# A change to a kernel

A Trainium2 kernel in raw Bass. Each change is traced through the code before it is run; then its result is given, and at the end why.

## The inputs

From the reference program:

~~~python
kernel_name = 'mk_decoder_postln_d2_seqx_r8_ca2f4a'
~~~

The reference program's inputs, by name, type and shape:

~~~text
x: float32 [4, 512, 128]
ctx_1024: float32 [4, 154, 128]
mask_Bx1xS2_if1: int32 [4, 1, 154]
mask_1x1xSxS2_ik0: int32 [1, 1, 512, 154]
L0_attn_qkv_w: float32 [384, 128]
L0_attn_qkv_b: float32 [384]
L0_attn_out_w: float32 [128, 128]
L0_attn_out_b: float32 [128]
L0_xattn_Wq: float32 [128, 128]
L0_xattn_bq: float32 [128]
L0_xattn_Wkv: float32 [128, 256]
L0_xattn_bkv: float32 [256]
L0_xattn_Wout: float32 [128, 128]
L0_xattn_bout: float32 [128]
L0_ffn_gamma_x: float32 [128]
L0_ffn_gamma_slot: float32 [128]
L0_ffn_slot_embeds: float32 [8, 64, 128]
L0_ffn_w1: float32 [128, 512]
L0_ffn_w2: float32 [512, 128]
L1_attn_Wq: float32 [128, 1024]
L1_attn_bq: float32 [1024]
L1_attn_Wk: float32 [128, 1024]
L1_attn_bk: float32 [1024]
L1_attn_Wv: float32 [128, 1024]
L1_attn_bv: float32 [1024]
L1_attn_Wproj: float32 [1024, 128]
L1_attn_bproj: float32 [128]
L1_attn_wq_feat: float32 [64, 32]
L1_attn_wk_feat: float32 [64, 32]
L1_xattn_Wq: float32 [128, 128]
L1_xattn_bq: float32 [128]
L1_xattn_Wk: float32 [128, 128]
L1_xattn_bk: float32 [128]
L1_xattn_Wv: float32 [128, 128]
L1_xattn_bv: float32 [128]
L1_xattn_Wo: float32 [128, 128]
L1_xattn_bo: float32 [128]
L1_ffn_in_proj_w: float32 [4, 384, 128]
L1_ffn_in_proj_b: float32 [4, 384]
L1_ffn_out_proj_w: float32 [4, 128, 128]
L1_ffn_out_proj_b: float32 [4, 128]
L1_ffn_ln1_w: float32 [4, 128]
L1_ffn_ln1_b: float32 [4, 128]
L1_ffn_lin1_w: float32 [4, 512, 128]
L1_ffn_lin1_b: float32 [4, 512]
L1_ffn_lin2_w: float32 [4, 128, 512]
L1_ffn_lin2_b: float32 [4, 128]
L1_ffn_ln2_w: float32 [4, 128]
L1_ffn_ln2_b: float32 [4, 128]
L1_ffn_gate_w: float32 [4, 128]
L1_ffn_gate_b: float32 [4]
~~~

## The kernel

This version passes the check below. Parts that the changes do not touch are left out, as marked.

~~~python
from contextlib import ExitStack
import concourse.bass as bass
from concourse import mybir
F32 = mybir.dt.float32
F16 = mybir.dt.float16
I32 = mybir.dt.int32
U32 = mybir.dt.uint32
ALU = mybir.AluOpType
ACT = mybir.ActivationFunctionType
AX = mybir.AxisListType
B, S, D = 4, 512, 128
H, DH = 16, 8
NG, GH = 4, 4
P = 128
# ... lines 15 to 23 stand in the diff
BIG = 60000.0
FH = 16
FD, FF = 64, 32
# ... lines 27 to 37 left out
class Attention:
    def __init__(self, name, kind, before, nk, wq, wk, wv, wo, bq, bk, bv, scale):
        self.name, self.kind, self.nk, self.before = name, kind, nk, before
        self.self_keys = kind in ("causal", "self")
        self.has_max = kind != "causal"
# ... lines 43 to 47 left out
        self.bq, self.bk, self.bv, self.scale, self.k_scale = bq, bk, bv, scale, 1.0
# ... lines 49 to 65 left out
    def place_select(self, i):
        if not self.has_max:
            return at(f"{self.name} select", 0.2 + 0.1 * i)
        return at(f"{self.name} select", 0.4 + 0.3 * i) if i < 2 else at(f"{self.name} max", 0.1 * i - 0.15)
# ... lines 70 to 79 left out
        for _, what, n in self.start():
# ... lines 81 to 83 left out
        for G in range(NG):
            for tile in range(self.tiles):
                steps = [("max", n) for n in self.steps_beside(G, tile)]
                out += steps[0:1] + [("select", i) for i in self.select_beside(G, tile)]
                out += [("score", G * self.tiles + tile)] + steps[1:]
                out += [("out", G - 1)] if self.follows("out", G, tile) else []
                out += [("turn", G + 1)] if self.has_max and self.follows("turn", G, tile) else []
        return out + [("out", NG - 1)]
    def bank_of(self, what, n):
        return self.order.index((what, n)) % 3
    def bank_before(self, what, n):
        p = self.order.index((what, n))
# ... lines 96 to 118 stand in the diff
        plan.extend([(f"norm x1 {s}", 7.4), (f"mlp {s}", 9), (f"norm y {s}", 9.6)])
    plan.extend([("norm 6", 6.2), ("store", 1)])
    starts = [sum(length for _, length in plan[:i]) for i in range(len(plan))]
# ... lines 122 to 124 left out
def at(phase, part=0.0):
    start, length = TIMELINE[phase]
    return start + length * part
# ... lines 128 to 138 left out
class Stream:
    def __init__(self, n, sb, psum, sem):
# ... lines 141 to 147 left out
        self.var = sb(name("var"), [P, 11, NT])
        self.rstd = sb(name("rstd"), [P, 11, NT])
# ... lines 150 to 156 stand in the diff
        self.o_sb = sb(name("o_sb"), [P, 2, S])
# ... lines 158 to 164 stand in the diff
        self.heads_T = sb(name("heads_T"), [P, S])
        self.xn = sb(name("xn"), [P, NT, D + 1])
        self.xn_T = sb(name("xn_T"), [P, S])
# ... lines 168 to 184 left out
        self.gw = sb(name("gw"), [P, 2])
        self.q_full, self.k_full = self.hid[:, 0, :], self.hid[:, 1, :]
# ... lines 187 to 194 stand in the diff
        self.den, self.dinv = self.o_sb[0:FH, 0, :], self.o_sb[0:FH, 1, :]
        self.slots, self.slots_T = self.heads, self.heads_T
        self.kx, self.kx_T = self.heads, self.heads_T
        self.proc, self.z, self.x1 = self.heads_1, self.heads, self.heads
        self.nm_row = self.hid[0:2, 0, :].bitcast(F16).rearrange("p (w s) -> p w s", w=2)
# ... lines 200 to 202 left out
        self.p = psum(name("psum"), [P, 4, S])
        self.bank = [self.p[:, k, :] for k in range(4)]
        self.bank16 = [self.p[:, k, :].bitcast(F16) for k in range(4)]
        self.y = self.p[:, 3, :].rearrange("p (t d) -> p t d", t=NT)
# ... lines 207 to 218 stand in the diff
        self.normed = sig("normed")
        self.max_scored, self.reduced, self.m_parts_ready = sig("max_scored"), sig("reduced"), sig("m_parts_ready")
        self.m_turned, self.m_rows = sig("m_turned"), sig("m_rows")
        self.mix_normed, self.logits, self.logits_max = sig("mix_normed"), sig("logits"), sig("logits_max")
# ... lines 223 to 236 left out
def build(nc, t):
    with ExitStack() as ctx:
        def sb(name, shape, dt=F32):
            return ctx.enter_context(nc.sbuf_tensor(name, shape, dt))
# ... lines 241 to 243 left out
        def sem(name):
            sems.append(ctx.enter_context(nc.semaphore(name)))
# ... lines 246 to 257 stand in the diff
        half = sb("half", [P, NT])
        cols = sb("cols", [P, 6])
        cols_s = sb("cols_s", [P, 6])
        rows = sb("rows", [P, 9, D])
# ... lines 262 to 275 left out
        bias_q = sb("bias_q", [P, NT, SKP], F16)
        bias_kq = sb("bias_kq", [P, 2, S], F16)
        squares = sb("squares", [P, D])
        load_f, load_w, load_c, setup = sem("load_f"), sem("load_w"), sem("load_c"), sem("setup")
        composed, composed_out = sem("composed"), sem("composed_out")
        dve_step = sem("dve_step")
        streams = [Stream(n, sb, psum, sem) for n in range(2)]
# ... lines 283 to 290 stand in the diff
            .rearrange("p (t k) -> p t k", t=NT)
        mask_kq = s1.pt[:, 1, 2:4, :].bitcast(I32)
        def attentions(w):
            out = []
            head_scale = DH ** -0.5
            out.append(Attention("lin", "causal", [], S, w_a[:, 0, :], w_a[:, 1, :], w_a[:, 2, :], w_a[:, 3, :],
                                 cols_s[:, 0:1], cols_s[:, 1:2], rows[:, 0, :], LSCALE))
            out[-1].k_scale = LSCALE
            out.append(Attention("cross 0", "cross_key", out[:], SKP, w_a[:, 4, :], w_a[:, 5, :], w_a[:, 6, :], w_a[:, 7, :],
                                 cols_s[:, 2:3], cols[:, 3:4], rows[:, 2, :], head_scale))
            out.append(Attention("cross 1", "cross_full", out[:], SKP, w_a[:, 8, :], w_a[:, 9, :], w_a[:, 10, :],
                                 w_a[:, 11, :], cols_s[:, 4:5], cols[:, 5:6], rows[:, 4, :], head_scale))
            for s in range(TOPK):
                out.append(Attention(f"expert {s}", "self", out[:], S, w.ew[:, 0:D], w.ew[:, D:2 * D],
                                     w.ew[:, 2 * D:3 * D], w.ew[:, EO:EO + D], w.ebq[:, s:s + 1],
                                     w.ew[:, EIN - 1:EIN], w.er[:, 0, :], head_scale))
                out[-1].expert = s
            return out
        with nc.Block() as block:
            @block.sync
            def _(sp):
# ... lines 312 to 327 stand in the diff
                                 (slot_raw[:, :, :], t["slots"]),
                                 (gate_w[:, :], t["gate_w"]), (gate_b[:, :], t["gate_b"])):
                    sp.dma_start(dst, src).then_inc(load_w, 16)
                sp.wait_ge(setup, 1)
                sp.dma_start(mask_q[:, :, 0:SK], t["mask_q"]).then_inc(load_w, 16)
                sp.dma_start(mask_kq[:, 0, :], t["mask_kq"][0:P]).then_inc(load_w, 16)
                sp.dma_start(mask_kq[0:SK - P, 1, :], t["mask_kq"][P:SK]).then_inc(load_w, 16)
            @block.vector
            def _(dve):
                step = [0]
                def link(ins):
                    step[0] += 1
                    ins.then_inc(dve_step, 1)
                    dve.wait_ge(dve_step, step[0])
                nc.vector.memset(mask_kq[:, 1, :], 0)
                nc.vector.memset(mask_q[:, :, :], 0).then_inc(setup, 1)
                nc.vector.memset(ones[:, :], 1.0)
# ... lines 345 to 350 stand in the diff
                    nc.vector.memset(w.proc[:, :, D:D + 1], 1.0)
# ... lines 352 to 366 left out
                nc.vector.tensor_scalar(s0.var[:, 0, :], s0.var[:, 0, :], 1e-24, None, ALU.max).then_inc(s0.var_ready, 1)
                dve.wait_ge(s0.rstd_ready, 1)
# ... lines 369 to 379 left out
                nc.vector.tensor_copy(slot_T[:, :], s1.bank[1]).then_inc(composed_out, 1)
# ... lines 381 to 386 left out
            def _(pool):
                pool.wait_ge(s0.var_ready, 1)
                nc.gpsimd.tensor_tensor(s0.rstd[:, 0, :], s0.var[:, 0, :], half[:, :], ALU.pow).then_inc(s0.rstd_ready, 1)
            @block.tensor
            def _(pe):
# ... lines 392 to 394 left out
                for h in range(FH):
                    G, g = divmod(h, GH)
                    out = slice(h * FF, (h + 1) * FF)
                    mm(s0.bank[0][:, out], wq_t[:, h, :], feat[:, 0, :], start=True, stop=True)
                    mm(s0.bank[1][:, out], wk_t[:, h, :], feat[:, 1, :], start=True, stop=True)
                    mm(s0.bank[2][:, out], bias_rep[:, h, :], feat[:, 1, :], start=True, stop=True)
# ... lines 401 to 407 stand in the diff
                last.then_inc(composed, 1)
                pe.wait_ge(composed_out, 1)
                for h in range(FH):
                    last = mm(s0.bank[h // 4][:, (h % 4) * D:(h % 4 + 1) * D], wv_t[:, h, :], wp[:, h, :],
# ... lines 412 to 416 left out
        with nc.Fori(0, B // 2) as b:
            with nc.Block() as block:
# ... lines 419 to 421 left out
                def _(sp):
                    def stream(n, w):
                        one = lambda a: of_batch(a, n)
                        yield -LAG * n
                        sp.dma_start(w.x_T[:, :], one(t["x_T"])).then_inc(w.x_loaded, 16)
                        sp.dma_start(w.x[:, :, 0:D], one(t["x"]).rearrange("(t p) d -> p t d", p=P)).then_inc(w.x_loaded, 16)
                        sp.dma_start(w.mask_k[:, 0:SK], one(t["mask_k"])).then_inc(w.mask_loaded, 16)
                        sp.dma_start(w.c_T[:, 0:SK], one(t["ctx_T"])).then_inc(w.ctx_loaded, 16)
# ... lines 430 to 439 stand in the diff
                            if s == 0:
                                sp.wait_ge(w.g_top, 1)
                            else:
                                sp.wait_ge(w.projected, expert.past("projected") + 3)
                                sp.wait_ge(w.biased, expert.past("biased") + 2)
                            e = sp.value_load(w.idx8[0:1, s:s + 1], min_val=0, max_val=NE - 1)
                            sp.dma_start(w.ew[:, 0:EIN], t["ew"][bass.ds(e, 1)].squeeze(0)[:, 0:EIN]).then_inc(w.e_in, 16)
                            if s:
                                yield at("mlp 0", 1.0)
                                sp.wait_ge(w.e_y2, s)
                            sp.dma_start(w.ew[:, EIN:EWN], t["ew"][bass.ds(e, 1)].squeeze(0)[:, EIN:EWN])\
                                .then_inc(w.e_rest, 16)
                            if s:
                                yield at("norm y 0", 1.0)
                                sp.wait_ge(w.e_done, s)
# ... lines 455 to 457 left out
                        sp.wait_ge(w.x_done, 6)
# ... lines 459 to 461 left out
                    for w in streams:
                        sp.wait_ge(w.stored, 16)
                @block.gpsimd
                def _(pool):
                    def stream(w):
                        npow = [0]
                        def residual(bias, ready, count, src):
                            pool.wait_ge(ready, count)
                            nc.gpsimd.tensor_tensor(w.xb[:, :, :], src, bias.unsqueeze(1).to_broadcast([P, NT, D]),
                                                    ALU.add).then_inc(w.xb_done, 1)
                        def rsqrt():
                            k = npow[0]
                            pool.wait_ge(w.var_ready, k + 1)
# ... lines 475 to 480 stand in the diff
                        yield at("norm 1", 0.3)
# ... lines 482 to 487 stand in the diff
                        yield at("norm 3", 0.8)
                        residual(rows[:, 6, :], w.x_done, 3, x)
                        yield at("norm 4", 0.3)
# ... lines 491 to 496 stand in the diff
                            yield at(f"expert {s} select", 0.5)
# ... lines 498 to 511 left out
                def _(pe):
                    mm, tr = nc.tensor.matmul, nc.tensor.transpose
                    def turn(w, bank, src, name):
# ... lines 515 to 517 left out
                    def attention(w, a):
# ... lines 519 to 521 left out
                        mm(bank[1][:, 0:a.nk], a.wk, src[:, 0:a.nk], start=True, stop=True).then_inc(w.projected, 1)
# ... lines 523 to 531 left out
                        def take_bank(what, n):
                            k, before = a.bank_of(what, n), a.bank_before(what, n)
                            if before is not None:
                                pe.wait_ge(held_until[before[0]], a.past(counted[before[0]]) + before[1] + 1)
                            elif k < 2:
                                pe.wait_ge(w.biased, a.past("biased") + 2)
                            else:
                                pe.wait_ge(w.v_ready, a.past("v_ready") + 1)
                            return k
                        def select_rows(i):
                            G, keys = i // 2, i % 2 == 0
# ... lines 543 to 551 stand in the diff
                                pe.wait_ge(w.stacked, a.past("stacked") + 2 * G + 2)
# ... lines 553 to 574 stand in the diff
                            if tile == 0:
                                if a.has_max:
# ... lines 577 to 600 stand in the diff
                            done = G * a.tiles + min(GH * (kt + 1), a.tiles)
                            if a.has_max:
                                pe.wait_ge(w.weighted, a.past("weighted") + done)
                            else:
                                pe.wait_ge(w.diagonal, a.past("diagonal") + done)
                            if kt == 0 and G:
                                pe.wait_ge(w.o_out, a.past("o_out") + G)
                            if u == 0:
                                pe.wait_ge(w.v_ready, a.past("v_ready") + 1)
# ... lines 610 to 612 left out
                            for g in range(GH):
                                k0, k1 = (32 * g, 32 * g + 32) if rest else (0, P)
                                lo = kt * P if a.kind == "causal" else 0
# ... lines 616 to 620 left out
                        def turn_outputs(G):
                            k = take_bank("out", G)
                            pe.wait_ge(w.o_out, a.past("o_out") + G + 1)
# ... lines 624 to 656 left out
                                if a.has_max and a.follows("turn", G, tile):
# ... lines 658 to 663 left out
                        pe.wait_ge(w.normed, a.past("normed") + NG)
# ... lines 665 to 676 left out
                    def stream(w):
                        lin, cross0, cross1, *experts = attentions(w)
                        bank = w.bank
                        yield at("lin select")
                        pe.wait_ge(w.x_loaded, 32)
                        yield from attention(w, lin)
# ... lines 683 to 689 stand in the diff
                        pe.wait_ge(w.mix_normed, 1)
                        turn(w, bank[0], w.xn, "xn")
# ... lines 692 to 708 left out
                        for j in range(NT):
                            yield at("weights", j / (2 * NT))
                            pe.wait_ge(w.logits_max, NT + 2 + j)
                            mm(bank[j], scale_rows[:, :], w.nm_row[:, 0, :], start=False, stop=True,
                               skip_group_check=True).then_inc(w.rescored, 1)
# ... lines 714 to 717 left out
                        for j in range(NT):
# ... lines 719 to 726 left out
                            mm(bank[k], scale_rows[:, :], w.nm_row[:, 1, :], start=False, stop=True).then_inc(w.rescored, 1)
# ... lines 728 to 846 left out
                def _(act):
                    actv, copy = nc.scalar.activation, nc.scalar.copy
                    def take(w, dst, bank, name):
                        act.wait_ge(w.turned, turn_no(name))
                        copy(dst, bank).then_inc(w.turned_out, 1)
                    def attention(w, a):
                        yield at(f"{a.name} select")
                        act.wait_ge(w.projected, a.past("projected") + 1)
                        actv(w.k_full[:, 0:a.nk], w.bank[1][:, 0:a.nk], ACT.Identity, bias=a.bk,
                             scale=a.k_scale).then_inc(w.biased, 1)
                        act.wait_ge(w.projected, a.past("projected") + 2)
                        if a.expert is not None:
                            act.wait_ge(w.e_bias, a.expert + 1)
                        actv(w.q_full, w.bank[0], ACT.Identity, bias=a.bq, scale=a.scale).then_inc(w.biased, 1)
# ... lines 861 to 881 stand in the diff
                            if a.kind == "causal":
                                lo = tile // GH * P
                                copy(w.pt[:, u % 2, g, lo:S], bank[:, lo:S]).then_inc(w.weighted, 1)
                            else:
                                actv(w.pt[:, u % 2, g, :], bank, ACT.Exp).then_inc(w.weighted, 1)
                        def outputs(G):
                            act.wait_ge(w.pv_done, a.past("pv_done") + (G + 1) * a.units)
                            if G >= 2:
                                act.wait_ge(w.o_turned, a.past("o_turned") + G - 1)
                            copy(w.o_sb[:, G % 2, :], w.bank[3]).then_inc(w.o_out, 1)
# ... lines 892 to 908 left out
                    def stream(w):
# ... lines 910 to 916 left out
                        def rows_out(which):
                            act.wait_ge(w.rows_turned, which + 1)
                            copy(w.nm_row[:, which, :], w.bank16[0][0:2, 0:S]).then_inc(w.rows_out, 1)
# ... lines 920 to 960 left out
                        actv(w.gexp[0:1, 4:6], w.gdiff[0:1, 4:6], ACT.Exp).then_inc(w.g_exp, 1)
# ... lines 962 to 972 left out
                def _(dve):
                    V = nc.vector
                    step = [0]
                    def link(ins):
                        step[0] += 1
                        ins.then_inc(dve_step, 1)
                        dve.wait_ge(dve_step, step[0])
                    def attention(w, a):
                        for i, (full, hi, lo, n) in enumerate(((w.k_full, w.k_hi, w.k_lo, a.nk),
                                                               (w.q_full, w.q_hi, w.q_lo, S))):
                            yield at(f"{a.name} select", 0.1 + 0.05 * i)
                            dve.wait_ge(w.biased, a.past("biased") + i + 1)
# ... lines 985 to 987 left out
                            V.tensor_tensor(lo[:, 0:n], full[:, 0:n], hi[:, 0:n], ALU.subtract).then_inc(w.split, 1)
                        yield at(f"{a.name} select", 0.2)
                        dve.wait_ge(w.projected, a.past("projected") + 3)
                        if a.expert is not None:
                            dve.wait_ge(w.e_rest, 32 * (a.expert + 1))
                        V.tensor_tensor(w.v[:, 0:a.units, 0:H * (DH + 1)].rearrange("p k (h c) -> p k h c", h=H)[:, :, :, 0:DH],
                                        w.bank[2][:, 0:a.units * D].rearrange("p (k h d) -> p k h d", k=a.units, h=H),
                                        a.bv.rearrange("p (h d) -> p h d", h=H).unsqueeze(1)
                                        .to_broadcast([P, a.units, H, DH]), ALU.add).then_inc(w.v_ready, 1)
                        if a.expert == 0:
                            yield at("expert 0 select", 0.25)
                            dve.wait_ge(w.g_exp, 1)
                            link(V.reciprocal(w.gsum[0:1, 1:2], w.gsum[0:1, 0:1]))
                            V.tensor_scalar(w.gw1[:, :], w.gexp[0:1, 4:6], w.gsum[0:1, 1:2], None, ALU.mult)\
                                .then_inc(w.g_weights, 1)
# ... lines 1003 to 1016 stand in the diff
                            if a.self_keys:
                                qt, g = i // GH, i % GH
# ... lines 1019 to 1026 stand in the diff
                            dve.wait_ge(w.reduced, a.past("reduced") + (G + 1) * a.msteps)
                            link(V.tensor_scalar(w.m_full[:, :, :], w.neg_max[:, G, :, :], MCAP, 1.0 / MSCALE,
# ... lines 1029 to 1040 stand in the diff
                            dve.wait_ge(w.weighted, a.past("weighted") + G * a.tiles + tile + 1)
                            block_ = w.pt[:, u % 2, g, kt * P:(kt + 1) * P]
                            V.tensor_tensor(block_, block_, causal[:, :], ALU.mult).then_inc(w.diagonal, 1)
                        def normalise(G):
                            dve.wait_ge(w.o_turned, a.past("o_turned") + G + 1)
                            if G >= 2:
                                dve.wait_ge(w.normed, a.past("normed") + G - 1)
# ... lines 1048 to 1050 left out
                                link(V.tensor_scalar(rden, o[:, :, :, DH], 1e-6 * LSCALE ** 2 if a.kind == "causal" else 1e-30,
                                                     None, ALU.max))
# ... lines 1053 to 1056 left out
                            V.tensor_tensor(w.heads[:, :, c:c + GH * DH].rearrange("p t (g d) -> p t g d", g=GH),
                                            o[:, :, :, 0:DH], rden.unsqueeze(3).to_broadcast([P, NT, GH, DH]),
                                            ALU.mult).then_inc(w.normed, 1)
# ... lines 1060 to 1069 left out
                                if tile and a.has_max and a.follows("turn", G, tile - 1):
# ... lines 1071 to 1102 left out
                    def stream(w):
                        lin, cross0, cross1, *experts = attentions(w)
                        npow, nxb = [0], [0]
                        def add_residual(ready, count, phase):
# ... lines 1107 to 1110 left out
                            link(V.tensor_tensor(w.r[:, :, :], w.y, w.xb[:, :, :], ALU.add))
                        def new_x(phase):
                            last = yield from layernorm(w, npow, phase, w.x)
# ... lines 1114 to 1121 stand in the diff
                        yield from attention(w, cross0)
                        yield from add_residual(w.y_ready, 2, "norm 2")
# ... lines 1124 to 1134 left out
                        for which in range(2):
# ... lines 1136 to 1144 left out
                            V.tensor_tensor(w.nm_parts[:, which, :, 1], w.nm_full[:, which, :], w.nm_parts[:, which, :, 0],
                                            ALU.subtract).then_inc(w.logits_max, 1)
# ... lines 1147 to 1198 left out
                        V.tensor_reduce(w.xsum[:, :], w.x_T[:, :], AX.X, ALU.add).then_inc(w.g_sum, 1)
# ... lines 1200 to 1208 left out
                        for s in range(TOPK):
# ... lines 1210 to 1219 left out
                            V.tensor_tensor(w.x1, w.norm, wide(3), ALU.add).then_inc(w.e_x1, 1)
# ... lines 1221 to 1226 left out
                            ins = V.scalar_tensor_tensor(out=out, in0=w.norm, scalar=w.gw[:, s:s + 1], in1=prev,
# ... lines 1228 to 1233 left out
                    by_plan(stream(s0), stream(s1))
            nc.all_engine_barrier()
            nc.gpsimd.sem_clear(range(sems[0].num, sems[-1].num + 1))
# ... lines 1237 to 1270 stand in the diff
    i = {k: np.asarray(a) for k, a in i.items()}
    cut = lambda w: w.reshape(-1, P, w.shape[1]).transpose(1, 0, 2)
    per_head = lambda w: w.reshape(FH, FD, D).transpose(1, 0, 2)
# ... lines 1274 to 1315 left out
~~~

## The check

Each version is built for the chip and then run in the instruction-level simulator with its race detector on. The run must end, and the outputs must be finite and agree with the reference within bounds. A version can fail by a data race, a semaphore race, a deadlock, NaN or inf, wrong values, a read of memory that it has not written, or a refusal by the build. The simulator fills memory that was never written with NaN and refuses most reads of bytes that still belong to an earlier tile. The race detector takes semaphore waits and drains, with what follows from them, as order. Queue order serves between TensorE's matmuls and transposes, except in the row-tile case below; on another engine it does not order a compute instruction's write after an earlier compute instruction's read, whatever the distance. It also counts as data races, when nothing orders them, two engines on one PSUM bank and 32-partition quadrant, reads included; two matmuls from different row tiles of one tiling mode into one bank and quadrant; and two Pool instructions in which different Q7 cores both read or both write the same 16 partitions, the cores being counted from each operand's start partition. A wait on an engine's compute instruction covers its earlier compute instructions. Most reads of SBUF or PSUM bytes last written under another tensor's name are refused, padding included.

## Change 1, to the kernel above

~~~diff
--- before.py
+++ after.py
@@ -15,9 +15,10 @@
 NT = S // P
 SK = 154
 SKP = P + 32
-ST = 3 * GH * DH
-MR = ST + 2 * GH
-MK = MR + 1
+HR = 32
+ST = 3 * DH
+MR = ST + 1
+MK = MR + 2
 LSCALE = 1024.0
 MSCALE = 256.0
 MCAP = 1.6e7
@@ -96,23 +97,19 @@
         return self.order[p - 3] if p >= 3 else None
     def past(self, what):
         return sum(a.counts[what] for a in self.before)
-    def rows(self, with_max):
-        if self.kind == "cross_key":
-            return MK
-        return MR if self.has_max and with_max else ST
 def timeline():
     plan = []
     def attention(name, select, first, group):
         plan.extend([(f"{name} select", select), (f"{name} max", first)])
         plan.extend([(f"{name} group {G}", group) for G in range(NG)])
         plan.append((f"{name} tail", 5))
-    attention("lin", 9, 1, 16)
+    attention("lin", 7, 1, 16)
     plan.append(("norm 1", 6.2))
-    attention("cross 0", 6, 12, 12)
+    attention("cross 0", 5, 10, 10)
     plan.extend([("norm 2", 6.2), ("unit norm", 4.25), ("logits", 16.1), ("weights", 14), ("slots", 6),
                  ("hidden", 6.9), ("processed", 4), ("combine", 5), ("norm 3", 6.2), ("queries", 6), ("keys", 8),
                  ("sums", 4.65), ("scale", 8), ("spread", 6), ("features", 5), ("norm 4", 6.2)])
-    attention("cross 1", 6, 12, 12)
+    attention("cross 1", 5, 10, 10)
     plan.extend([("norm 5", 6.2), ("gate", 6)])
     for s in range(TOPK):
         attention(f"expert {s}", 6, 24.2, 24)
@@ -150,7 +147,8 @@
         self.c_T = sb(name("c_T"), [P, SKP + 96])
         self.mask_k = sb(name("mask_k"), [1, SKP], I32)
         self.bias_k = sb(name("bias_k"), [1, SKP], F16)
-        self.k_st = sb(name("k_st"), [P, NG, GH, S], F16)
+        self.k_st = sb(name("k_st"), [P, NG, S], F16)
+        self.k_rest = sb(name("k_rest"), [P, NG, GH, HR], F16)
         self.q_st = sb(name("q_st"), [P, NG, S], F16)
         self.v = sb(name("v"), [P, NT, H * (DH + 1) + 32 - DH - 1])
         self.pt = sb(name("pt"), [P, 2, GH, S])
@@ -158,7 +156,8 @@
         self.hid = sb(name("hid"), [P, NT, S])
         self.neg_max = sb(name("neg_max"), [P, NG, NT, GH])
         self.m_full = sb(name("m_full"), [P, NT, GH])
-        self.m_parts = sb(name("m_parts"), [P, NT, 2, GH], F16)
+        self.m_parts = sb(name("m_parts"), [P, NT, P], F16)
+        self.m_part = self.m_parts[:, :, :].rearrange("p t (g r) -> p t g r", g=GH)
         self.rden = sb(name("rden"), [P, 2, NT, GH])
         self.heads_1 = sb(name("heads"), [P, NT, D + 1])
         self.heads = self.heads_1[:, :, 0:D]
@@ -187,8 +186,6 @@
         self.q_hi, self.q_lo = [self.hid[:, 2, :].bitcast(F16)[:, i * S:(i + 1) * S] for i in range(2)]
         self.k_hi, self.k_lo = [self.hid[:, 3, :].bitcast(F16)[:, i * S:(i + 1) * S] for i in range(2)]
         self.kp = self.hid
-        self.k_dense = self.pt[:, 1, 0:2, :].rearrange("p a b -> p (a b)").bitcast(F16)\
-            .rearrange("p (g k) -> p g k", g=NG)
         self.disp, self.comb = self.pt[:, 0, :, :], self.pt[:, 1, :, :]
         self.qp, self.qn = self.disp, self.comb
         self.kpre = self.o_sb
@@ -207,12 +204,12 @@
         self.four = self.p[:, 0:2, 0:2 * (D + 1)].rearrange("p a (b d) -> p a b d", b=2)
         sig = lambda what: sem(name(what))
         self.x_loaded, self.ctx_loaded, self.stored = sig("x_loaded"), sig("ctx_loaded"), sig("stored")
-        self.mask_loaded, self.bias_ready, self.bias_placed = sig("mask_loaded"), sig("bias_ready"), sig("bias_placed")
+        self.mask_loaded, self.bias_ready, self.k_spread = sig("mask_loaded"), sig("bias_ready"), sig("k_spread")
         self.x_done, self.xb_done = sig("x_done"), sig("xb_done")
         self.var_ready, self.rstd_ready = sig("var_ready"), sig("rstd_ready")
         self.turned, self.turned_out = sig("turned"), sig("turned_out")
         self.projected, self.biased, self.split = sig("projected"), sig("biased"), sig("split")
-        self.selected, self.stacked, self.k_masked = sig("selected"), sig("stacked"), sig("k_masked")
+        self.selected, self.stacked = sig("selected"), sig("stacked")
         self.v_ready, self.y_ready = sig("v_ready"), sig("y_ready")
         self.scored, self.weighted, self.diagonal = sig("scored"), sig("weighted"), sig("diagonal")
         self.pv_done, self.o_out, self.o_turned = sig("pv_done"), sig("o_out"), sig("o_turned")
@@ -246,12 +243,16 @@
             return sems[-1]
         eye = sb("eye", [P, P])
         causal = sb("causal", [P, P])
-        colmask = sb("colmask", [P, GH])
+        quadmask = sb("quadmask", [P, GH])
+        kq_cols = sb("kq_cols", [P, 2])
+        k_col, q_col = kq_cols[:, 0:1], kq_cols[:, 1:2]
         headmask = sb("headmask", [P, NG, FH])
         eye16 = sb("eye16", [P, P], F16)
         bigeye = sb("bigeye", [P, P], F16)
-        select = sb("select", [P, 2, NG, ST], F16)
-        select_q = sb("select_q", [P, 2, NG, ST], F16)
+        bigrep = sb("bigrep", [HR, P], F16)
+        mask_row = sb("mask_row", [1, P], F16)
+        select = sb("select", [P, 2, NG, P], F16)
+        select_q = sb("select_q", [P, 2, NG, P], F16)
         scale_rows = sb("scale_rows", [2, P], F16)
         headrep = sb("headrep", [FH, NG, P])
         ones = sb("ones", [1, P])
@@ -283,8 +284,7 @@
         s0, s1 = streams
         wq_t, wk_t, wv_t = [a[0:FD].rearrange("p t (a d) -> p (t a) d", d=D)
                             for a in (s0.pt[:, 0, :, :], s0.pt[:, 1, :, :], s0.hid[:, :, :])]
-        wp, bias_rep = [s0.k_st[0:FD, i:i + 2, :, :].rearrange("p a b k -> p (a b k)").bitcast(F32)
-                        .rearrange("p (h d) -> p h d", h=FH) for i in (0, 2)]
+        wp, bias_rep = sb("wp", [FD, FH, D]), sb("bias_rep", [FD, FH, D])
         bias_rep_v = s1.hid[0:FD, 0, :].rearrange("p (h f) -> p h f", h=FH)
         slot_raw = s1.pt[:, 0, 0, :].rearrange("p (t d) -> p t d", t=NT)
         mask_q = s1.pt[:, 1, 0:2, :].rearrange("p a b -> p (a b)").bitcast(I32)[:, 0:NT * SKP]\
@@ -312,16 +312,17 @@
                 for dst, src in ((feat[:, :, :], t["feat"]), (fbias[:, :, :], t["fbias"]), (wq_t[:, :, :], t["wq_t"]),
                                  (wk_t[:, :, :], t["wk_t"]), (wp[:, :, :], t["wp"]), (wv_t[:, :, :], t["wv_t"])):
                     sp.dma_start(dst, src).then_inc(load_f, 16)
+                c32, c16 = 2 * P + GH + NG * FH, 3 * P
                 for dst, src in ((eye[:, :], t["c32"][:, 0:P]),
-                                 (causal[:, :], t["c32"][:, P:2 * P]), (colmask[:, :], t["c32"][:, 2 * P:2 * P + GH]),
-                                 (headmask[:, :, :], t["c32"][:, 2 * P + GH:2 * P + GH + NG * FH]),
+                                 (causal[:, :], t["c32"][:, P:2 * P]), (quadmask[:, :], t["c32"][:, 2 * P:2 * P + GH]),
+                                 (headmask[:, :, :], t["c32"][:, 2 * P + GH:c32]),
+                                 (kq_cols[:, :], t["c32"][:, c32:c32 + 2]),
                                  (headrep[:, :, :], t["headrep"]),
                                  (eye16[:, :], t["c16"][:, 0:P]), (bigeye[:, :], t["c16"][:, P:2 * P]),
-                                 (select[:, :, :, :], t["c16"][:, 2 * P:2 * P + 2 * NG * ST]),
-                                 (select_q[:, :, :, :], t["c16"][:, 2 * P + 2 * NG * ST:]),
-                                 (s0.k_st[ST:MR, :, :, :], t["krows"]), (s1.k_st[ST:MR, :, :, :], t["krows"]),
-                                 (s0.q_st[MR:MK, :, :], t["bigrow"]), (s1.q_st[MR:MK, :, :], t["bigrow"]),
-                                 (scale_rows[:, :], t["scale_rows"])):
+                                 (bigrep[:, :], t["c16"][0:HR, 2 * P:c16]),
+                                 (select[:, :, :, :], t["c16"][:, c16:c16 + 2 * NG * P]),
+                                 (select_q[:, :, :, :], t["c16"][:, c16 + 2 * NG * P:]),
+                                 (mask_row[:, :], t["mask_row"]), (scale_rows[:, :], t["scale_rows"])):
                     sp.dma_start(dst, src).then_inc(load_c, 16)
                 for dst, src in ((cols[:, :], t["cols"]), (rows[:, :, :], t["rows"].partition_broadcast(P)),
                                  (w_a[:, :, :], t["w_a"]), (w1[:, :], t["w1"]), (w2[:, :, :], t["w2"]),
@@ -345,6 +346,7 @@
                 nc.vector.memset(half[:, :], -0.5)
                 for w in streams:
                     nc.vector.memset(w.c_T[:, :], 0.0)
+                    nc.vector.memset(w.m_parts[:, :, :], 0.0)
                     nc.vector.memset(w.mask_k[:, :], 0)
                     nc.vector.memset(w.x[:, :, D:D + 1], 1.0)
                     nc.vector.memset(w.xn[:, :, D:D + 1], 1.0)
@@ -401,7 +403,7 @@
                     mm(s1.bank[0][FF * g:FF * (g + 1), G:G + 1], feat[:, 0, :], fbias[:, 0, h:h + 1], start=True, stop=True)
                     mm(s0.bank[3][FF * g:FF * (g + 1), G * D:(G + 1) * D], bias_rep_v[:, h, :], wp[:, h, :],
                        start=True, stop=True)
-                pe.wait_ge(load_c, 16 * 14)
+                pe.wait_ge(load_c, 16 * 12)
                 pe.wait_ge(setup, 3)
                 for j in range(NT):
                     last = nc.tensor.transpose(s1.bank[1][:, j * P:(j + 1) * P], s0.slots[:, j, :], eye[:, :])
@@ -430,10 +432,6 @@
                         for i in range(1, 4):
                             sp.dma_start(w.c_T[:, P + 32 * i:P + 32 * i + SK - P], one(t["ctx_T"])[:, P:SK])\
                                 .then_inc(w.ctx_loaded, 16)
-                        yield at("lin select", 0.1)
-                        sp.wait_ge(w.bias_ready, 1)
-                        sp.dma_start(w.k_st[MR:MK, :, :, 0:SKP].rearrange("p a b k -> p (a b) k"),
-                                     w.bias_k[:, :].unsqueeze(1).to_broadcast([1, H, SKP])).then_inc(w.bias_placed, 16)
                         expert = attentions(w)[3]
                         for s in range(TOPK):
                             yield at("gate", 0.5) if s == 0 else at("expert 0 select", 1.0)
@@ -475,6 +473,13 @@
                             nc.gpsimd.tensor_tensor(w.rstd[:, k, :], w.var[:, k, :], half[:, :], ALU.pow)\
                                 .then_inc(w.rstd_ready, 1)
                             npow[0] += 1
+                        def spread_rest(a):
+                            pool.wait_ge(w.stacked, a.past("stacked") + 2 * NG)
+                            nc.gpsimd.tensor_tensor(w.k_rest[:, :, :, :],
+                                                    w.k_st[:, :, P:SKP].unsqueeze(2).to_broadcast([P, NG, GH, HR]),
+                                                    quadmask[:, :].unsqueeze(1).unsqueeze(3).to_broadcast([P, NG, GH, HR]),
+                                                    ALU.mult).then_inc(w.k_spread, 1)
+                        _, cross0, cross1, *_ = attentions(w)
                         x = w.x[:, :, 0:D]
                         yield at("lin select")
                         residual(rows[:, 1, :], w.x_loaded, 32, x)
@@ -482,6 +487,8 @@
                         rsqrt()
                         yield at("norm 1", 0.8)
                         residual(rows[:, 3, :], w.x_done, 1, x)
+                        yield at("cross 0 max", 0.9)
+                        spread_rest(cross0)
                         for phase in ("norm 2", "unit norm", "norm 3"):
                             yield at(phase, 0.3)
                             rsqrt()
@@ -491,6 +498,8 @@
                         rsqrt()
                         yield at("norm 4", 0.8)
                         residual(rows[:, 5, :], w.x_done, 4, x)
+                        yield at("cross 1 max", 0.9)
+                        spread_rest(cross1)
                         yield at("norm 5", 0.3)
                         rsqrt()
                         for s in range(TOPK):
@@ -543,9 +552,12 @@
                             if i < 2:
                                 pe.wait_ge(w.split, a.past("split") + i + 1)
                             n, hi, lo, sel = (a.nk, w.k_hi, w.k_lo, select) if keys else (S, w.q_hi, w.q_lo, select_q)
-                            out = bank[take_bank("select", i)][0:ST, 0:n]
+                            out, masked = bank[take_bank("select", i)][:, 0:n], keys and a.kind == "cross_key"
                             mm(out, sel[:, 0, G, :], hi[:, 0:n], start=True, stop=False)
-                            mm(out, sel[:, 1, G, :], lo[:, 0:n], start=False, stop=True).then_inc(w.selected, 1)
+                            last = mm(out, sel[:, 1, G, :], lo[:, 0:n], start=False, stop=not masked)
+                            if masked:
+                                last = mm(out, mask_row[:, :], w.bias_k[:, :], start=False, stop=True)
+                            last.then_inc(w.selected, 1)
                         def max_step(n):
                             G, i = divmod(n, a.msteps)
                             if i == 0:
@@ -553,22 +565,25 @@
                             out = bank[take_bank("max", n)]
                             if a.self_keys:
                                 qt, g = i // GH, i % GH
-                                mm(out[:, 0:a.nk], w.q_st[0:ST, G, qt * P:(qt + 1) * P], w.k_st[0:ST, G, g, 0:a.nk],
+                                r = slice(HR * g, HR * g + MR)
+                                mm(out[:, 0:a.nk], w.q_st[r, G, qt * P:(qt + 1) * P], w.k_st[r, G, 0:a.nk],
                                    start=True, stop=True).then_inc(w.max_scored, 1)
                                 return
-                            qt, g = i // 2, 2 * (i % 2)
-                            out, K = out[:, 0:2 * SKP].rearrange("p (j k) -> p j k", j=2), a.rows(False)
-                            last = mm(out, w.q_st[0:K, G, qt * P:(qt + 1) * P], w.k_st[0:K, G, g:g + 2, 0:SKP],
-                                      start=True, stop=a.kind == "cross_key")
+                            q2, g = i // GH, i % GH
+                            r = slice(HR * g, HR * g + MR)
+                            for j in range(2):
+                                qt = 2 * q2 + j
+                                last = mm(out[:, j * SKP:(j + 1) * SKP], w.q_st[r, G, qt * P:(qt + 1) * P], w.k_st[r, G, 0:SKP],
+                                          start=j == 0, stop=True, skip_group_check=True)
                             if a.kind == "cross_full":
-                                last = mm(out, bigeye[:, :], bias_q[:, qt, :].unsqueeze(1).to_broadcast([P, 2, SKP]),
-                                          start=False, stop=True)
+                                last = mm(out[:, 0:2 * SKP].rearrange("p (j k) -> p j k", j=2), bigeye[:, :],
+                                          bias_q[:, 2 * q2:2 * q2 + 2, :], start=False, stop=True, skip_group_check=True)
                             last.then_inc(w.max_scored, 1)
                         def turn_max(G):
                             k = take_bank("turn", G)
                             pe.wait_ge(w.m_parts_ready, a.past("m_parts") + G + 1)
                             for qt in range(NT):
-                                last = tr(w.bank16[k][ST:MR, qt * P:(qt + 1) * P], w.m_parts[:, qt, :, :], eye16[:, :])
+                                last = tr(w.bank16[k][:, qt * P:(qt + 1) * P], w.m_parts[:, qt, :], eye16[:, :])
                             last.then_inc(w.m_turned, 1)
                         def score(G, tile):
                             k = take_bank("score", G * a.tiles + tile)
@@ -577,24 +592,20 @@
                                     pe.wait_ge(w.m_rows, a.past("m_rows") + G + 1)
                                 else:
                                     pe.wait_ge(w.stacked, 2 * G + 2)
-                                    pe.wait_ge(w.k_masked, G + 1)
-                            K = a.rows(True)
                             if a.self_keys or tile < GH:
                                 kt, g = divmod(tile, GH)
                                 lo = kt * P if a.kind == "causal" else 0
-                                out = bank[k]
-                                last = mm(out[:, lo:S], w.k_st[0:K, G, g, kt * P:(kt + 1) * P], w.q_st[0:K, G, lo:S],
+                                out, r = bank[k], slice(HR * g, HR * g + (MK if a.has_max else ST))
+                                last = mm(out[:, lo:S], w.k_st[r, G, kt * P:(kt + 1) * P], w.q_st[r, G, lo:S],
                                           start=True, stop=a.kind != "cross_full")
                                 if a.kind == "cross_full":
                                     last = mm(out, bigeye[:, :], bias_kq[:, 0, :], start=False, stop=True)
                             else:
-                                for g in range(GH):
-                                    out = w.p[32 * g:32 * g + 32, k, :]
-                                    last = mm(out, w.k_st[0:K, G, g, P:SKP], w.q_st[0:K, G, :], start=True,
-                                              stop=a.kind != "cross_full")
-                                    if a.kind == "cross_full":
-                                        last = mm(out, bigeye[0:32, 0:32], bias_kq[0:32, 1, :], start=False, stop=True,
-                                                  tile_position=(0, 32 * g))
+                                if G == 0:
+                                    pe.wait_ge(w.k_spread, 1 if a.kind == "cross_key" else 2)
+                                last = mm(bank[k], w.k_rest[:, G, :, :], w.q_st[:, G, :], start=True, stop=a.kind != "cross_full")
+                                if a.kind == "cross_full":
+                                    last = mm(bank[k], bigrep[:, :], bias_kq[0:HR, 1, :], start=False, stop=True)
                             last.then_inc(w.scored, 1)
                         def weigh(u):
                             G, kt = divmod(u, a.units)
@@ -683,7 +694,7 @@
                         yield from turn_x(w, 1)
                         yield at("cross 0 select")
                         pe.wait_ge(w.ctx_loaded, 16 * 4)
-                        pe.wait_ge(w.bias_placed, 16)
+                        pe.wait_ge(w.bias_ready, 1)
                         pe.wait_ge(w.turned_out, turn_no("x 1"))
                         yield from attention(w, cross0)
                         yield at("unit norm", 0.8)
@@ -861,21 +872,16 @@
                         def stack_rows(i):
                             G, keys = i // 2, i % 2 == 0
                             act.wait_ge(w.selected, a.past("selected") + i + 1)
-                            if keys and a.kind == "causal":
-                                copy(w.k_dense[0:ST, G, :], w.bank[a.bank_of("select", i)][0:ST, :]).then_inc(w.stacked, 1)
-                                return
-                            if not keys:
-                                copy(w.q_st[0:ST, G, :], w.bank[a.bank_of("select", i)][0:ST, :]).then_inc(w.stacked, 1)
-                                return
-                            for g in range(GH):
-                                last = actv(w.k_st[0:ST, G, g, 0:a.nk], w.bank[a.bank_of("select", i)][0:ST, 0:a.nk], ACT.Identity,
-                                            scale=colmask[0:ST, g:g + 1])
-                            last.then_inc(w.stacked, 1)
+                            bank = w.bank[a.bank_of("select", i)]
+                            if keys:
+                                actv(w.k_st[:, G, 0:a.nk], bank[:, 0:a.nk], ACT.Identity, bias=k_col).then_inc(w.stacked, 1)
+                            elif a.kind == "cross_key":
+                                actv(w.q_st[:, G, :], bank, ACT.Identity, bias=q_col).then_inc(w.stacked, 1)
+                            else:
+                                copy(w.q_st[:, G, :], bank).then_inc(w.stacked, 1)
                         def weights(G, tile):
                             u, g = G * a.units + tile // GH, tile % GH
                             act.wait_ge(w.scored, a.past("scored") + G * a.tiles + tile + 1)
-                            if a.kind == "causal" and u == 1 and g == 0:
-                                act.wait_ge(w.k_masked, NG)
                             if u >= 2 and g == 0:
                                 act.wait_ge(w.pv_done, a.past("pv_done") + u - 1)
                             bank = w.bank[a.bank_of("score", G * a.tiles + tile)]
@@ -1003,14 +1009,6 @@
                             yield at("expert 0 select", 0.5)
                             dve.wait_ge(w.g_spread, 1)
                             V.tensor_copy(w.gw[:, :], w.bank[3][:, 8:10]).then_inc(w.g_ready, 1)
-                        if a.kind == "causal":
-                            for G in range(NG):
-                                yield a.place_select(2 * G)
-                                dve.wait_ge(w.stacked, 2 * G + 1)
-                                for g in range(GH):
-                                    last = V.tensor_scalar(w.k_st[0:ST, G, g, 0:a.nk], w.k_dense[0:ST, G, 0:a.nk],
-                                                           colmask[0:ST, g:g + 1], None, ALU.mult)
-                                last.then_inc(w.k_masked, 1)
                         def reduce(n):
                             G, i = divmod(n, a.msteps)
                             dve.wait_ge(w.max_scored, a.past("max_scored") + n + 1)
@@ -1019,8 +1017,8 @@
                                 V.tensor_reduce(w.neg_max[:, G, qt, g:g + 1], w.bank[a.bank_of("max", n)][:, 0:a.nk], AX.X, ALU.max,
                                                 negate=True).then_inc(w.reduced, 1)
                             else:
-                                qt, g = i // 2, 2 * (i % 2)
-                                V.tensor_reduce(w.neg_max[:, G, qt, g:g + 2],
+                                q2, g = i // GH, i % GH
+                                V.tensor_reduce(w.neg_max[:, G, 2 * q2:2 * q2 + 2, g],
                                                 w.bank[a.bank_of("max", n)][:, 0:2 * SKP].rearrange("p (j k) -> p j k", j=2), AX.X,
                                                 ALU.max, negate=True).then_inc(w.reduced, 1)
                         def parts(G):
@@ -1029,12 +1027,12 @@
                                                  ALU.min, ALU.mult))
                             if G:
                                 dve.wait_ge(w.m_turned, a.past("m_turned") + G)
-                            link(V.tensor_copy(w.m_parts[:, :, 0, :], w.m_full[:, :, :]))
-                            V.tensor_tensor(w.m_parts[:, :, 1, :], w.m_full[:, :, :], w.m_parts[:, :, 0, :], ALU.subtract)\
+                            link(V.tensor_copy(w.m_part[:, :, :, MR], w.m_full[:, :, :]))
+                            V.tensor_tensor(w.m_part[:, :, :, MR + 1], w.m_full[:, :, :], w.m_part[:, :, :, MR], ALU.subtract)\
                                 .then_inc(w.m_parts_ready, 1)
                         def m_rows(G):
                             dve.wait_ge(w.m_turned, a.past("m_turned") + G + 1)
-                            V.tensor_copy(w.q_st[ST:MR, G, :], w.bank16[a.bank_of("turn", G)][ST:MR, 0:S])\
+                            V.tensor_tensor(w.q_st[:, G, :], w.bank16[a.bank_of("turn", G)][:, 0:S], w.q_st[:, G, :], ALU.add)\
                                 .then_inc(w.m_rows, 1)
                         def diagonal(G, tile):
                             u, (kt, g) = G * a.units + tile // GH, divmod(tile, GH)
@@ -1114,8 +1112,7 @@
                             last.then_inc(w.x_done, 1)
                         yield at("lin select")
                         dve.wait_ge(w.mask_loaded, 16)
-                        V.tensor_scalar(w.bias_k[:, :], w.mask_k[:, :], 0, -BIG, ALU.is_equal, ALU.mult)
-                        V.memset(w.q_st[ST:MR, :, :], 0.0).then_inc(w.bias_ready, 1)
+                        V.tensor_scalar(w.bias_k[:, :], w.mask_k[:, :], 0, -BIG, ALU.is_equal, ALU.mult).then_inc(w.bias_ready, 1)
                         yield from attention(w, lin)
                         yield from add_residual(w.y_ready, 1, "norm 1")
                         yield from new_x("norm 1")
@@ -1237,34 +1234,35 @@
             nc.all_engine_barrier()
 def constants():
     import numpy as np
-    c32 = np.zeros((P, 2 * P + GH + NG * FH), np.float32)
+    c32 = np.zeros((P, 2 * P + GH + NG * FH + 2), np.float32)
     p = np.arange(P)
     c32[:, 0:P] = np.eye(P)
     c32[:, P:2 * P] = p[:, None] <= p[None, :]
     for g in range(GH):
-        c32[:, 2 * P + g] = (p % 32) // DH == g
+        c32[:, 2 * P + g] = p // HR == g
     for G in range(NG):
         for g in range(GH):
             c32[32 * g:32 * g + 32, 2 * P + GH + G * FH + GH * G + g] = 1
+    c32[:, -2] = MSCALE * ((p % HR >= MR) & (p % HR < MK))
+    c32[:, -1] = BIG * (p % HR == ST)
     headrep = np.zeros((FH, NG, P), np.float32)
     for h in range(FH):
         headrep[h, h // GH, (h % GH) * FF:(h % GH + 1) * FF] = 1
-    sel = np.zeros((2, P, 2, NG, ST), np.float16)
-    for G in range(NG):
+    sel = np.zeros((2, P, 2, NG, P), np.float16)
+    for h in range(H):
+        G, g = divmod(h, GH)
         for part in range(3):
-            for c in range(32):
-                sel[0, 32 * G + c, int(part == 1), G, 32 * part + c] = 1
-                sel[1, 32 * G + c, int(part == 2), G, 32 * part + c] = 1
-    c16 = np.concatenate([np.eye(P), BIG * np.eye(P), sel[0].reshape(P, -1), sel[1].reshape(P, -1)], 1).astype(np.float16)
-    krow = np.zeros((2, GH, NG, GH), np.float16)
-    for g in range(GH):
-        krow[:, g, :, g] = MSCALE
-    krow = krow.reshape(2 * GH, NG, GH, 1)
+            for c in range(DH):
+                row = HR * g + DH * part + c
+                sel[0, DH * h + c, int(part == 1), G, row] = 1
+                sel[1, DH * h + c, int(part == 2), G, row] = 1
+    bigrep = np.zeros((P, P))
+    bigrep[0:HR] = BIG * np.tile(np.eye(HR), GH)
+    c16 = np.concatenate([np.eye(P), BIG * np.eye(P), bigrep, sel[0].reshape(P, -1), sel[1].reshape(P, -1)], 1)
     return {
-        "c32": c32, "c16": c16, "headrep": headrep,
-        "krows": np.ascontiguousarray(np.broadcast_to(krow, (2 * GH, NG, GH, S))),
+        "c32": c32, "c16": c16.astype(np.float16), "headrep": headrep,
+        "mask_row": (p[None, :] % HR == ST).astype(np.float16),
         "scale_rows": np.full((2, P), MSCALE, np.float16),
-        "bigrow": np.full((1, NG, S), BIG, np.float16),
     }
 def layout(i):
     import numpy as np
~~~

### Trace

1. The diff, hunk by hunk.
 - Constants: HR=32, ST=24, MR=25, MK=27. `rows()` goes, and phase lengths change.
 - Stream: `k_st` becomes [P,NG,S]. `k_rest` is new. `m_parts` becomes [P,NT,P] with view `m_part`. `k_dense` goes. Semaphores `bias_placed` and `k_masked` go and `k_spread` comes.
 - Build: `quadmask`, `kq_cols`, `bigrep`, `mask_row` and wider `select`/`select_q`. `wp` and `bias_rep` get their own tensors.
 - sync: the `load_c` DMA list changes.
 - vector: `m_parts` is zeroed.
 - tensor: `pe.wait_ge(load_c, 16 * 14)` becomes `16 * 12`.
 - sync stream: the mask-row DMA goes.
 - gpsimd: `spread_rest` at cross 0 and cross 1.
 - tensor: select, max, turn and score are rewritten.
 - scalar: `stack_rows`. vector: masking is removed; `reduce`, `parts`, `m_rows` and the bias setup change.
 - Host constants follow the new layout.

2. Row layout. Head h=4G+g takes rows 32g+8·part+c, from channel 8h+c. For h=0 these are rows 0..23. For h=6 (G=1, g=2) they are 64..87, and for h=15 they are 96..119. The key selection takes lo in part 1 and the query selection takes lo in part 2, so the product is hi·hi + lo·hi + hi·lo. Rows 24 (mask), 25 and 26 (maximum) lie inside the quadrant. The highest row read is 96+26=122. Rows 27..31 are written as zeros by the full 128-column selection.

3. Is the mask row right? For cross_key, `mask_row` adds −60000 at row 32g+24 of the key bank, and `q_col` supplies 60000 there. 60000 fits fp16. `bias_k` is written by vector and `pe.wait_ge(w.bias_ready, 1)` precedes cross 0. For other kinds both row-24 values are zero. The K=1 matmul is in another tiling mode than the K=128 one before it, and queue order serves.

4. Cross maxima. SKP=160, so step (q2=0,g=0) fills columns 0..159 and 160..319, and step 7 is (q2=1,g=3). Could the second matmul, with `start=j == 0` false, add to old data? The Trainium skill's PSUM page says that the first flag clears the bits of the whole bank on the written quadrants. The second matmul therefore overwrites its own columns. The cross_full matmul then adds over 320 columns, all of whose bits are set. Both key matmuls use row tile g, and `bigeye` is K=128, another mode. `reduce` writes [P,2] at `2 * q2:2 * q2 + 2, g`, which matches.

5. Does the wider `m_rows` write meet matmuls still reading `q_st[:, G, :]`? Before it comes m_turned, before that m_parts_ready, and before that `dve.wait_ge(w.reduced, ...)` for all msteps of G. Those waited for max_scored. The read of `q_st` by vector is ordered after the scalar write through the same chain. Unused turn rows are zero because `m_parts` was memset and only rows 25 and 26 of each quadrant are rewritten. One input is in PSUM and one in SBUF, which is legal for VectorE.

6. `spread_rest` reads SBUF only, with three free dimensions. It waits for 8 stacks, and PE waits for `k_spread` 1 or 2 before G=0, tile 4. The later overwrite of `k_st` by scalar comes after PE has passed that wait. Cross 1's write of `k_rest` follows cross 1's stacking, whose select matmuls follow cross 0's reads in PE's order. `place_select` puts i=7 at 0.55 of the max phase, earlier than 0.9. The body of `start` is left out, so the full order cannot be confirmed, but nothing printed contradicts it.

7. `k_rest` as stationary operand has 4·32=128 columns. Quadrant g' of the output receives only quadrant g' of the keys. `bigrep` repeats the 32-key mask in four blocks. That is consistent.

8. Constant loads. `c32` is 2P+4+64+2 wide, and `kq_cols` takes its last two columns, MSCALE and BIG. `c16` is 384+2048 wide, and its slices 384..1407 and 1408..2431 match `select` and `select_q`. `mask_row` is [1,P] on both sides. The values and shapes agree.

9. Does `16 * 12` match the list? The old list held eye, causal, colmask, headmask, headrep, eye16, bigeye, select, select_q, two krows, two bigrow and scale_rows: 14, which agrees with the old wait. The new list is 1 eye, 2 causal, 3 quadmask, 4 headmask, 5 kq_cols, 6 headrep, 7 eye16, 8 bigeye, 9 bigrep, 10 select, 11 select_q, 12 mask_row, 13 scale_rows. Thirteen DMAs each add 16, for a total of 208, while PE waits for 192.

10. Does queue order save the short wait? All thirteen are issued by sync without a wait between them. The Trainium skill's DMA page says completion is not FIFO per issuing engine, and that increments of DMAs sharing a semaphore can fill the count before an earlier one has landed. So 192 can be met by any twelve completed DMAs, or by a mix of partial ones. Eye may be the missing one when this wait passes. `setup` at 3 counts vector's work and comes after this wait. No printed line waits for 208 before it. Other `load_c` waits, if any, are in left-out lines.

11. The old `wp` alias on `k_st` goes. The new `wp` and `bias_rep` add 16 KiB per partition, while `k_st` shrinks by 12 KiB in each stream. `k_rest` adds 1 KiB, `m_parts` grows by slightly under 1 KiB, and the selection tensors grow by 1 KiB together. The total falls, so space is no concern.

12. Weighing. The layout, the mask, the maxima and the Pool spreading hold in the printed code. The `load_c` wait is short by one DMA on every schedule, so different sets of increments can meet it. A constant may not yet have landed when that same wait passes. The forecast is a semaphore race at `pe.wait_ge(load_c, 16 * 12)`, with a reported data race on a constant as the alternative.

Verdict before the run: it fails with a semaphore race (chance of passing: 6 in 100).

### Result

The version failed with a semaphore race.

~~~text
SemaphoreRace: PE (I-238) waits for semaphore $102 load_c >= 192, which can be met by SP (I-58) (incremented it to 16), SP (I-59) (incremented it to 32), SP (I-60) (incremented it to 48), SP (I-61) (incremented it to 64), SP (I-62) (incremented it to 80), SP (I-63) (incremented it to 96), SP (I-64) (incremented it to 112), SP (I-65) (incremented it to 128), SP (I-66) (incremented it to 144), SP (I-67) (incremented it to 160), SP (I-68) (incremented it to 176), SP (I-69) (incremented it to 192) and also by SP (I-59) (incremented it to 32), SP (I-60) (incremented it to 48), SP (I-61) (incremented it to 64), SP (I-62) (incremented it to 80), SP (I-63) (incremented it to 96), SP (I-64) (incremented it to 112), SP (I-65) (incremented it to 128), SP (I-66) (incremented it to 144), SP (I-67) (incremented it to 160), SP (I-68) (incremented it to 176), SP (I-69) (incremented it to 192), SP (I-70)
~~~

## Trying a fix

Steps 9 and 10 found it. PE (I-238) is `pe.wait_ge(load_c, 16 * 12)`: 192 is met by I-58 to I-69, or by I-59 onward with I-70, where the message is cut. Thirteen loads need 208; no other printed `load_c` wait has the slip.

~~~diff
--- before.py
+++ after.py
@@ -404,5 +404,5 @@
                     mm(s0.bank[3][FF * g:FF * (g + 1), G * D:(G + 1) * D], bias_rep_v[:, h, :], wp[:, h, :],
                        start=True, stop=True)
-                pe.wait_ge(load_c, 16 * 12)
+                pe.wait_ge(load_c, 16 * 13)
                 pe.wait_ge(setup, 3)
                 for j in range(NT):
~~~

The thirteen DMAs of the printed list add 208, so a wait for 208 can be met only when every constant has landed, `eye` included. No load is left over to stand in for another, and the count is reachable, so the wait cannot hang. The patch takes no space. The remaining risk is a second fault hidden so far, in the row tiles of the maxima or in the order around `spread_rest`; the printed waits cover both. Chance of passing: 87 in 100.

The patched version passed the check.

The pass confirms that a wait for all thirteen loads cures the fault; the patched version was not run on a chip. It gives up none of the change, and the order it adds is the order needed. The forecast's "the printed waits cover both" says too much: the maxima rest on `held_until` and the order around `spread_rest` on `start`, whose definitions are left out. The pass itself covers them, for the check.

## Why change 1 failed

A wait on a semaphore shared by DMAs proves that all have landed only when it demands their full sum. The Trainium skill's DMA page gives the reason: completion is not FIFO per issuing engine, and DMAs in flight on one semaphore can fill each other's count. Before the change, fourteen loads stood against `16 * 14`. By that page a chip could also pass the short wait with a constant not yet landed.

The trace in hindsight. The forecast was right. Step 9 decided it, by counting the list against the wait, and step 10 gave the reason. One remark in step 2 is too narrow: 122 is the highest row of the head slices alone, while the matmul on `w.k_rest[:, G, :, :]` and `w.q_st[:, G, :]` and the addition in `m_rows` read all 128 rows. This does no harm, since rows 27 to 31 of each quadrant hold zeros. Step 6 left the full phase order open because `start` is left out, and step 10 left open any other `load_c` waits. The patched version differs from the failing one in this wait alone. Its pass settles, for the check, the questions of layout, maxima, Pool spreading and space that steps 2 to 8 and 11 take up. Of the data race named in step 12 as an alternative, the check reports none in the patched version.

To carry over. When a change adds or removes DMAs in a list that shares one semaphore, count the entries of the new list and compare 16 times that number with every wait meant to cover the whole list.
